# A change to a kernel

A Trainium2 kernel in Tile for eight cores. Each change is traced through the code before it is run; then its result is given, and at the end why.

## The inputs

From the reference program:

~~~python
kernel_name = 'mk_audio_tower_d1_tok_audfeat512_r4_a30714'
~~~

The reference program's inputs, by name, type and shape, before any split over the cores:

~~~text
x: bfloat16 [64, 375, 128]
L0_tok_W: bfloat16 [128, 2048]
L0_tok_b: bfloat16 [128]
L0_attn_w_qkv: bfloat16 [128, 384]
L0_attn_w_out: bfloat16 [128, 128]
L0_attn_b_out: bfloat16 [128]
L0_ffn_w1: bfloat16 [64, 128, 256]
L0_ffn_b1: bfloat16 [64, 256]
L0_ffn_w2: bfloat16 [64, 256, 128]
L0_ffn_b2: bfloat16 [64, 128]
L0_ffn_router_w: bfloat16 [128, 64]
L0_ffn_router_b: bfloat16 [64]
~~~

## The kernel

This version passes the check below.

~~~python
import numpy as np
import ml_dtypes
from concourse import mybir
BF = mybir.dt.bfloat16
F32 = mybir.dt.float32
AF = mybir.ActivationFunctionType
OP = mybir.AluOpType
AX = mybir.AxisListType
NP = 4
NT = 46
TOK = 368
E = 64
H = 256
D = 128
def input_shard_spec():
    return {"x": (("core_a", "core_b", "hbm"), None, None)}
def _consts():
    bf = ml_dtypes.bfloat16
    ident = np.eye(128, dtype=np.float32)
    kmask = np.zeros((128, 8, NT), np.float32)
    for h in range(8):
        kmask[16 * h:16 * h + 16, h, :] = 0.25
    vmask = np.zeros((128, 34), np.float32)
    vmask[0:46, 0:16] = 1.0
    vmask[46:92, 16:32] = 1.0
    vmask[0:46, 32] = 1.0
    vmask[46:92, 33] = 1.0
    allc = np.concatenate([ident, kmask.reshape(128, -1), vmask], axis=1)
    return allc.astype(bf)
def kernel(tc, ins, outs):
    nc = tc.nc
    x, out = ins["x"], outs[0]
    ctab = nc.inline_tensor(_consts(), name="ctab")
    NC_ = 128 + 8 * NT + 34
    with tc.sbuf_pool(name="big", bufs=1) as big, tc.sbuf_pool(name="wk", bufs=2) as wk:
        cst = big.tile([128, NC_], BF, name="cst")
        ident = cst[:, 0:128]
        kmask = cst[:, 128:128 + 8 * NT]
        vmask = cst[:, 128 + 8 * NT:NC_]
        X = big.tile([96, NP, 8, 128], BF, name="X")
        xT = [big.tile([128, 1032], BF, name=f"xT{j}") for j in range(NP)]
        xTv = [t[:, 0:1024].rearrange("d (r s m) -> d r s m", r=8, s=2) for t in xT]
        nc.vector.memset(X[64:96, 3, :, :], 0.0)
        for j in range(NP):
            nc.gpsimd.memset(xT[j][:, 0:1024].rearrange("d (a m) -> d a m", m=64)[:, :, 48:64], 0.0)
            nc.gpsimd.memset(xT[j][:, 1024:1032], 0.0)
        xf = x[:, :, :].flatten().rearrange("(r d) -> r d", d=128)
        def load_x(b, eng):
            j, s = divmod(b, 2)
            if b < 7:
                src = xf[375 * b:375 * b + 384, :].rearrange("(m r) d -> m r d", r=8)
                eng.dma_start(out=X[48 * s:48 * s + 48, j], in_=src)
            else:
                src = xf[375 * b:375 * b + 256, :].rearrange("(m r) d -> m r d", r=8)
                eng.dma_start(out=X[48:80, j], in_=src)
                src = xf[375 * b + 256:375 * b + 368, :].rearrange("(m r) d -> m r d", r=8)
                eng.dma_start(out=X[80:94, j], in_=src)
                src = xf[375 * b + 368:375 * b + 375, :].rearrange("(m r) d -> m r d", r=7)
                eng.dma_start(out=X[94:95, j, 0:7], in_=src)
        Wsb = big.tile([128, 2048], BF, name="Wsb")
        nc.scalar.dma_start(out=cst[:], in_=ctab[:, :])
        load_x(0, nc.sync)
        load_x(1, nc.scalar)
        for i in range(2):
            nc.sync.dma_start(out=Wsb[:, 1024 * i:1024 * i + 1024], in_=ins["L0_tok_W"][:, 1024 * i:1024 * i + 1024])
        for b in range(2, 8):
            load_x(b, nc.sync if b % 2 == 0 else nc.scalar)
        wqkv = big.tile([128, 384], BF, name="wqkv")
        nc.sync.dma_start(out=wqkv[:], in_=ins["L0_attn_w_qkv"][:, :])
        wout = big.tile([128, 128], BF, name="wout")
        nc.sync.dma_start(out=wout[:], in_=ins["L0_attn_w_out"][:, :])
        brow = big.tile([1, 2, 128], BF, name="brow")
        nc.sync.dma_start(out=brow[:, 0], in_=ins["L0_tok_b"][:].unsqueeze(0))
        nc.sync.dma_start(out=brow[:, 1], in_=ins["L0_attn_b_out"][:].unsqueeze(0))
        rw = big.tile([128, E], BF, name="rw")
        nc.sync.dma_start(out=rw[:], in_=ins["L0_ffn_router_w"][:, :])
        rbrow = big.tile([1, E], BF, name="rbrow")
        nc.sync.dma_start(out=rbrow[:], in_=ins["L0_ffn_router_b"][:].unsqueeze(0))
        b2sb = big.tile([E, D], BF, name="b2sb")
        nc.sync.dma_start(out=b2sb[:], in_=ins["L0_ffn_b2"][:, :])
        w1 = big.tile([128, E, H], BF, name="w1")
        w2 = big.tile([128, E, 2, D], BF, name="w2")
        w1d, w2d, b1d = ins["L0_ffn_w1"], ins["L0_ffn_w2"], ins["L0_ffn_b1"]
        nc.sync.dma_start(out=w1[127:128, :, :], in_=b1d[:, :].unsqueeze(0))
        lrows = []
        for k in range(8):
            lrow = wk.tile([1, 8, H], BF, name="lrow", bufs=3)
            nc.sync.dma_start(out=lrow[:], in_=w1d[8 * k:8 * k + 8, 127:128, :].rearrange("e d h -> d e h"))
            lrows.append(lrow)
            sl = slice(8 * k, 8 * k + 8)
            nc.sync.dma_start(out=w1[0:112, sl], in_=w1d[sl, 0:112, :].rearrange("e d h -> d e h"))
            nc.sync.dma_start(out=w1[112:127, sl], in_=w1d[sl, 112:127, :].rearrange("e d h -> d e h"))
            nc.sync.dma_start(out=w2[:, sl], in_=w2d[sl].rearrange("e (p c) d -> p e c d", c=2))
        ones = big.tile([1, 128], BF, name="ones")
        nc.vector.memset(ones[:], 1.0)
        nc.scalar.preload_act_table_set("natural_log_exp_and_others")
        Vbd = [big.tile([92, 2, 4, 34], BF, name=f"Vbd{j}") for j in range(NP)]
        for j in range(NP):
            nc.vector.tensor_copy(
                Vbd[j][:, :, :, 32:34].rearrange("p s g c -> p (s g) c"),
                vmask[0:92, 32:34].unsqueeze(1).to_broadcast([92, 8, 2]))
        x2 = [big.tile([128, 128], BF, name=f"x2_{j}") for j in range(NP)]
        for j in range(NP):
            nc.vector.memset(x2[j][:, 127:128], 1.0)
        rlast = big.tile([1, E], BF, name="rlast")
        nc.sync.dma_start(out=rlast[:], in_=ins["L0_ffn_router_w"][127:128, :])
        x2T = big.tile([128, NP, 2, NT], BF, name="x2T")
        h2 = [big.tile([128, 128], F32, name=f"h2_{j}") for j in range(NP)]
        lg = big.tile([128, NP, E], F32, name="lg")
        WT = big.tile([128, 16, 128], BF, name="WT")
        comb = big.tile([128, NP, E], BF, name="comb")
        combT = big.tile([E, NP, 2, NT], BF, name="combT")
        ysb = big.tile([128, NP, 2, 64], BF, name="ysb")
        nc.gpsimd.memset(ysb[:], 0.0)
        def rstd_of(mv, name):
            r = wk.tile([128, 1], F32, name=name + "l", bufs=4)
            nc.vector.tensor_scalar(r[:], mv[:, 1:2], 1e-5, None, op0=OP.add)
            r1 = wk.tile([128, 1], F32, name=name + "m", bufs=4)
            nc.scalar.activation(r1[:], r[:], AF.Ln)
            r2 = wk.tile([128, 1], F32, name=name + "e", bufs=4)
            nc.scalar.activation(r2[:], r1[:], AF.Exp, scale=-0.5)
            return r2
        with tc.psum_pool(name="ph", bufs=1) as ph, tc.psum_pool(name="pw", bufs=4) as pw:
            hps = [ph.tile([128, 128], F32, name=f"hps{j}") for j in range(NP)]
            pr = pw.tile([128, 512], F32, name="p", tag="p")
            nc.tensor.matmul(pr[:, 0:E], ones[:], rlast[:], start=True, stop=True)
            rwp = big.tile([128, E], BF, name="rwp")
            nc.vector.tensor_tensor(rwp[:], rw[:], pr[:, 0:E], op=OP.subtract)
            nc.sync.dma_start(out=rwp[127:128, :], in_=rbrow[:])
            def xpose_x(j):
                pt = pw.tile([128, 8, 96], BF, name="p", tag="p")
                for r in range(8):
                    nc.tensor.transpose(pt[:, r], X[:, j, r, :], ident[0:96, 0:96])
                pv = pt[:].rearrange("d r (s m) -> d r s m", s=2)
                nc.scalar.copy(xTv[j][:, 0:4, :, 0:48], pv[:, 0:4])
                nc.vector.tensor_copy(xTv[j][:, 4:8, :, 0:48], pv[:, 4:8])
                nc.vector.memset(xTv[j][:, 7, :, 46:47], 0.0)
            def xpose_w(i):
                pt = pw.tile([128, 4, 128], BF, name="p", tag="p")
                Wv = Wsb[:].rearrange("e (d p) -> e p d", p=16)
                for q in range(4):
                    nc.tensor.transpose(pt[:, q], Wv[:, 4 * i + q, :], ident[:, :])
                if i % 2 == 0:
                    nc.scalar.copy(WT[:, 4 * i:4 * i + 4], pt[:])
                else:
                    nc.vector.tensor_copy(WT[:, 4 * i:4 * i + 4], pt[:])
            xpose_x(0)
            for i in range(4):
                xpose_w(i)
            for j in range(1, NP):
                xpose_x(j)
            for j in range(NP):
                nc.tensor.matmul(hps[j][:], ones[:], brow[:, 0], start=True, stop=False)
                for p in range(16):
                    r, off = p % 8, p // 8
                    nc.tensor.matmul(hps[j][:], xT[j][:, 128 * r + off:128 * r + off + 128], WT[:, p], start=False, stop=(p == 15))
                st = wk.tile([128, 6], F32, name="st", bufs=4)
                nc.vector.bn_stats(st[:], hps[j][:])
                mv = wk.tile([128, 2], F32, name="mv", bufs=4)
                nc.vector.bn_aggr(mv[:], st[:])
                rs = rstd_of(mv, "a")
                hn = wk.tile([128, 128], BF, name="hn", bufs=4)
                nc.vector.tensor_scalar(hn[:], hps[j][:], mv[:, 0:1], rs[:], op0=OP.subtract, op1=OP.mult)
                pt = pw.tile([128, 128], BF, name="p", tag="p")
                nc.tensor.transpose(pt[:], hn[:], ident[:, :])
                hnT = wk.tile([128, 2, 64], BF, name="hnT", bufs=4)
                nc.scalar.copy(hnT[:].rearrange("p s n -> p (s n)"), pt[:])
                hnd = wk.tile([128, 2, 2, NT], BF, name="hnd", bufs=4)
                nc.vector.tensor_copy(
                    hnd[:], pt[:].rearrange("p (s n) -> p s n", s=2)[:, :, 0:NT].unsqueeze(2).to_broadcast([128, 2, 2, NT]))
                pq = pw.tile([128, 512], F32, name="p", tag="p")
                nc.tensor.matmul(pq[:, 0:128], wqkv[:, 0:128], hnT[:].rearrange("p s n -> p (s n)"), start=True, stop=True)
                nc.tensor.matmul(pq[:, 128:256], wqkv[:, 128:256], hnT[:].rearrange("p s n -> p (s n)"), start=True, stop=True)
                for s in range(2):
                    nc.tensor.matmul(pq[0:92, 256 + 128 * s:384 + 128 * s],
                                     hnd[:, s].rearrange("p a n -> p (a n)"),
                                     wqkv[:, 256:384], start=True, stop=True)
                qk = wk.tile([128, 256], BF, name="qk", bufs=4)
                nc.scalar.copy(qk[:], pq[:, 0:256])
                nc.vector.tensor_tensor(
                    Vbd[j][:, :, :, 0:32].rearrange("p s g c -> p (s g) c"),
                    pq[0:92, 256:512].rearrange("p (a c) -> p a c", c=32),
                    vmask[0:92, 0:32].unsqueeze(1).to_broadcast([92, 8, 32]), op=OP.mult)
                Kbd = wk.tile([128, 2, 8, NT], BF, name="Kbd", bufs=2)
                for s in range(2):
                    nc.vector.tensor_tensor(
                        Kbd[:, s],
                        qk[:, 128 + 64 * s:128 + 64 * s + NT].unsqueeze(1).to_broadcast([128, 8, NT]),
                        kmask.rearrange("p (h k) -> p h k", h=8), op=OP.mult)
                ps = pw.tile([128, 8, NT], F32, name="p", tag="p")
                for s in range(2):
                    nc.tensor.matmul(ps[64 * s:64 * s + 64].rearrange("p h k -> p (h k)"),
                                     qk[:, 64 * s:64 * s + 64], Kbd[:, s].rearrange("p h k -> p (h k)"),
                                     start=True, stop=True)
                mx = wk.tile([128, 8], F32, name="mx", bufs=4)
                nc.vector.tensor_reduce(mx[:], ps[:], op=OP.max, axis=AX.X)
                sx = wk.tile([128, 8, NT], F32, name="sx", bufs=2)
                nc.vector.tensor_tensor(sx[:], ps[:], mx[:].unsqueeze(2).to_broadcast([128, 8, NT]), op=OP.subtract)
                P = wk.tile([128, 8 * NT], BF, name="P", bufs=2)
                nc.scalar.activation(P[:], sx[:].rearrange("p h k -> p (h k)"), AF.Exp)
                pp = pw.tile([92, 4, 128], BF, name="p", tag="p")
                for g in range(4):
                    nc.tensor.transpose(pp[:, g], P[:, 92 * g:92 * g + 92], ident[:, :])
                PT = wk.tile([92, 4, 128], BF, name="PT", bufs=2)
                nc.scalar.copy(PT[:], pp[:])
                po = pw.tile([128, 4, 34], F32, name="p", tag="p")
                for s in range(2):
                    for g in range(4):
                        nc.tensor.matmul(po[64 * s:64 * s + 64, g], PT[:, g, 64 * s:64 * s + 64], Vbd[j][:, s, g],
                                         start=True, stop=True, skip_group_check=True)
                ri = wk.tile([128, 4, 2], F32, name="ri", bufs=4)
                nc.vector.reciprocal(ri[:], po[:, :, 32:34])
                on = wk.tile([128, 8, 16], BF, name="on", bufs=4)
                nc.vector.tensor_tensor(
                    on[:].rearrange("p (g a) c -> p g a c", g=4),
                    po[:, :, 0:32].rearrange("p g (a c) -> p g a c", a=2),
                    ri[:].unsqueeze(3).to_broadcast([128, 4, 2, 16]), op=OP.mult)
                pt = pw.tile([128, 128], BF, name="p", tag="p")
                nc.tensor.transpose(pt[:], on[:].rearrange("p h c -> p (h c)"), ident[:, :])
                oT = wk.tile([128, 128], BF, name="oT", bufs=4)
                nc.scalar.copy(oT[:], pt[:])
                nc.tensor.matmul(hps[j][:], ones[:], brow[:, 1], start=False, stop=False, skip_group_check=True)
                nc.tensor.matmul(hps[j][:], oT[:], wout[:], start=False, stop=True, skip_group_check=True)
                st = wk.tile([128, 6], F32, name="st2", bufs=4)
                nc.vector.bn_stats(st[:], hps[j][:])
                mv = wk.tile([128, 2], F32, name="mv2", bufs=4)
                nc.vector.bn_aggr(mv[:], st[:])
                rs = rstd_of(mv, "b")
                nc.vector.tensor_scalar(x2[j][:, 0:127], hps[j][:, 0:127], mv[:, 0:1], rs[:], op0=OP.subtract, op1=OP.mult)
                pt = pw.tile([128, 2, 64], BF, name="p", tag="p")
                nc.tensor.transpose(pt[:].rearrange("p s n -> p (s n)"), x2[j][:], ident[:, :])
                x2s = wk.tile([128, 128], BF, name="x2s", bufs=4)
                nc.scalar.copy(x2s[:], pt[:].rearrange("p s n -> p (s n)"))
                nc.vector.tensor_copy(x2T[:, j], pt[:, :, 0:NT])
                nc.scalar.copy(h2[j][:], hps[j][:])
                pl = pw.tile([128, E], F32, name="p", tag="p")
                nc.tensor.matmul(pl[:], x2s[:], rwp[:], start=True, stop=True)
                nc.vector.tensor_copy(lg[:, j], pl[:])
            lm = wk.tile([128, NP], F32, name="lm")
            nc.vector.tensor_reduce(lm[:], lg[:], op=OP.max, axis=AX.X)
            e1 = wk.tile([128, NP, E], F32, name="e1")
            nc.vector.tensor_tensor(e1[:], lg[:], lm[:].unsqueeze(2).to_broadcast([128, NP, E]), op=OP.subtract)
            nc.scalar.activation(e1[:], e1[:], AF.Exp)
            sm = wk.tile([128, NP], F32, name="sm")
            nc.vector.tensor_reduce(sm[:], e1[:], op=OP.add, axis=AX.X)
            rsm = wk.tile([128, NP], F32, name="rsm")
            nc.vector.reciprocal(rsm[:], sm[:])
            z = wk.tile([128, NP, E], F32, name="z")
            nc.vector.scalar_tensor_tensor(z[:], e1[:], -1.0, rsm[:].unsqueeze(2).to_broadcast([128, NP, E]), op0=OP.add, op1=OP.mult)
            nc.scalar.activation(z[:], z[:], AF.Exp)
            nl = wk.tile([128, NP, E], F32, name="nl")
            nc.vector.tensor_scalar(nl[:], lg[:], -1.0, None, op0=OP.mult)
            for j in range(NP):
                for rnd in range(3):
                    m8 = wk.tile([128, 8], F32, name="m8", bufs=4)
                    nc.vector.max(m8[:], nl[:, j])
                    if rnd == 2:
                        nc.vector.memset(m8[:, 6:8], 3.0e38)
                    nc.vector.match_replace(nl[:, j], m8[:], nl[:, j], -3.0e38)
            cw = wk.tile([128, NP, E], F32, name="cw")
            nc.vector.scalar_tensor_tensor(cw[:], nl[:], -1.0e38, z[:], op0=OP.is_gt, op1=OP.mult)
            cs = wk.tile([128, NP], F32, name="cs")
            nc.vector.tensor_reduce(cs[:], cw[:], op=OP.add, axis=AX.X)
            rcs = wk.tile([128, NP], F32, name="rcs")
            nc.vector.reciprocal(rcs[:], cs[:])
            nc.vector.tensor_tensor(comb[:], cw[:], rcs[:].unsqueeze(2).to_broadcast([128, NP, E]), op=OP.mult)
            pc = pw.tile([E, NP, 2, 64], BF, name="p", tag="p")
            for j in range(NP):
                nc.tensor.transpose(pc[:, j].rearrange("p s n -> p (s n)"), comb[:, j], ident[:, :])
            nc.vector.tensor_copy(combT[:].rearrange("p j s n -> p (j s) n"),
                                  pc[:, :, :, 0:NT].rearrange("p j s n -> p (j s) n"))
        with tc.psum_pool(name="py", bufs=1) as py, tc.psum_pool(name="pf", bufs=2) as pf:
            y = py.tile([128, TOK], F32, name="y")
            x2f = x2T[:].rearrange("p j s n -> p (j s n)")
            combf = combT[:].rearrange("p j s n -> p (j s n)")
            lbs = []
            for k in range(8):
                lb = wk.tile([128, 8, H], BF, name="lb", bufs=2)
                nc.gpsimd.partition_broadcast(lb[:].rearrange("p e h -> p (e h)"), lrows[k][:].rearrange("p e h -> p (e h)"))
                lbs.append(lb)
                for q in range(2):
                    sl = slice(8 * k + 4 * q, 8 * k + 4 * q + 4)
                    nc.vector.tensor_tensor(w1[0:127, sl], w1[0:127, sl], lb[0:127, 4 * q:4 * q + 4], op=OP.subtract)
            cbs = []
            for k in range(8):
                crow = wk.tile([1, 8, TOK], BF, name="crow", bufs=2)
                nc.sync.dma_start(out=crow[:], in_=combf[8 * k:8 * k + 8, :])
                cb = wk.tile([128, 8, TOK], BF, name="cb", bufs=4)
                nc.gpsimd.partition_broadcast(cb[:].rearrange("p e t -> p (e t)"), crow[:].rearrange("p e t -> p (e t)"))
                cbs.append(cb)
            nc.tensor.matmul(y[:], b2sb[:], combf, start=True, stop=False)
            for e in range(E):
                hh = pf.tile([128, 2, 512], F32, name="hh")
                for c in range(2):
                    nc.tensor.matmul(hh[:, c, 0:TOK], w1[:, e, :].rearrange("d (p c) -> d c p", c=2)[:, c], x2f,
                                     start=True, stop=True)
                g = wk.tile([128, 2, TOK], BF, name="g", bufs=6)
                nc.scalar.activation(g[:], hh[:, :, 0:TOK], AF.Gelu)
                g2 = wk.tile([128, 2, TOK], BF, name="g2", bufs=4)
                nc.vector.tensor_tensor(g2[:], g[:], cbs[e // 8][:, e % 8].unsqueeze(1).to_broadcast([128, 2, TOK]), op=OP.mult)
                for c in range(2):
                    nc.tensor.matmul(y[:], w2[:, e, c], g2[:, c], start=False, stop=(e == E - 1 and c == 1))
            nc.scalar.copy(ysb[:].rearrange("p j s n -> p (j s) n")[:, :, 0:NT], y[:].rearrange("p (a n) -> p a n", n=NT))
            po = pf.tile([128, NP, 128], BF, name="po")
            osb = big.tile([128, NP, 128], BF, name="osb")
            for j in range(NP):
                nc.tensor.transpose(po[:, j], ysb[:, j].rearrange("p s n -> p (s n)"), ident[:, :])
                nc.vector.tensor_tensor(osb[:, j], po[:, j], h2[j][:], op=OP.add)
        every = big.tile([128, 8, NP * 128], BF, name="every")
        with tc.collective(replica_groups=[list(range(8))], shared_outs=[every[:]], sems=1) as cc:
            (recv,) = cc.sems
            inc = cc.remote_dma_broadcast_einops(every[:], osb[:].rearrange("p j d -> p (j d)"), remote_sem=recv, repeat="R p f -> S p R f")
            cc.wait_inc(recv, inc, acquire=[every[:]])
        ov = out[:, :, :].rearrange("(r j s) n d -> s n r j d", r=8, j=NP) if len(out.shape) == 3 else \
            out[:, :].rearrange("(r j s n) d -> s n r j d", r=8, j=NP, s=2)
        for s in range(2):
            for r in range(8):
                (nc.sync if r % 2 else nc.scalar).dma_start(
                    out=ov[s, :, r], in_=every[64 * s:64 * s + NT, r].rearrange("n (j d) -> n j d", j=NP))
~~~

## The check

Each version is built for the chip and then run in the instruction-level simulator with its race detector on. The run must end, and the outputs must be finite and agree with the reference within bounds. A version can fail by a data race, a semaphore race, a deadlock, NaN or inf, wrong values, a read of memory that it has not written, or a refusal by the build. The simulator fills memory that was never written with NaN and refuses most reads of bytes that still belong to an earlier tile. Tile gives a tile its slot at its first write; tiles of one tag take their slots in the order in which the code first writes them, while other ready work may be reordered; a deadlock over slots is found when the kernel is built.

## Change 1, to the kernel above

~~~diff
--- before.py
+++ after.py
@@ -32,7 +32,9 @@
     x, out = ins["x"], outs[0]
     ctab = nc.inline_tensor(_consts(), name="ctab")
     NC_ = 128 + 8 * NT + 34
-    with tc.sbuf_pool(name="big", bufs=1) as big, tc.sbuf_pool(name="wk", bufs=2) as wk:
+    ET = mybir.EngineType
+    with tc.sbuf_pool(name="big", bufs=1) as big, tc.sbuf_pool(name="wk", bufs=2) as wk, \
+            tc.manual_schedule(engines={ET.PE, ET.Activation, ET.DVE, ET.Pool}):
         cst = big.tile([128, NC_], BF, name="cst")
         ident = cst[:, 0:128]
         kmask = cst[:, 128:128 + 8 * NT]
@@ -40,47 +42,43 @@
         X = big.tile([96, NP, 8, 128], BF, name="X")
         xT = [big.tile([128, 1032], BF, name=f"xT{j}") for j in range(NP)]
         xTv = [t[:, 0:1024].rearrange("d (r s m) -> d r s m", r=8, s=2) for t in xT]
-        nc.vector.memset(X[64:96, 3, :, :], 0.0)
-        for j in range(NP):
-            nc.gpsimd.memset(xT[j][:, 0:1024].rearrange("d (a m) -> d a m", m=64)[:, :, 48:64], 0.0)
-            nc.gpsimd.memset(xT[j][:, 1024:1032], 0.0)
         xf = x[:, :, :].flatten().rearrange("(r d) -> r d", d=128)
-        def load_x(b, eng):
-            j, s = divmod(b, 2)
-            if b < 7:
-                src = xf[375 * b:375 * b + 384, :].rearrange("(m r) d -> m r d", r=8)
-                eng.dma_start(out=X[48 * s:48 * s + 48, j], in_=src)
-            else:
-                src = xf[375 * b:375 * b + 256, :].rearrange("(m r) d -> m r d", r=8)
-                eng.dma_start(out=X[48:80, j], in_=src)
-                src = xf[375 * b + 256:375 * b + 368, :].rearrange("(m r) d -> m r d", r=8)
-                eng.dma_start(out=X[80:94, j], in_=src)
-                src = xf[375 * b + 368:375 * b + 375, :].rearrange("(m r) d -> m r d", r=7)
-                eng.dma_start(out=X[94:95, j, 0:7], in_=src)
         Wsb = big.tile([128, 2048], BF, name="Wsb")
-        nc.scalar.dma_start(out=cst[:], in_=ctab[:, :])
-        load_x(0, nc.sync)
-        load_x(1, nc.scalar)
-        for i in range(2):
-            nc.sync.dma_start(out=Wsb[:, 1024 * i:1024 * i + 1024], in_=ins["L0_tok_W"][:, 1024 * i:1024 * i + 1024])
-        for b in range(2, 8):
-            load_x(b, nc.sync if b % 2 == 0 else nc.scalar)
         wqkv = big.tile([128, 384], BF, name="wqkv")
-        nc.sync.dma_start(out=wqkv[:], in_=ins["L0_attn_w_qkv"][:, :])
         wout = big.tile([128, 128], BF, name="wout")
-        nc.sync.dma_start(out=wout[:], in_=ins["L0_attn_w_out"][:, :])
         brow = big.tile([1, 2, 128], BF, name="brow")
-        nc.sync.dma_start(out=brow[:, 0], in_=ins["L0_tok_b"][:].unsqueeze(0))
-        nc.sync.dma_start(out=brow[:, 1], in_=ins["L0_attn_b_out"][:].unsqueeze(0))
         rw = big.tile([128, E], BF, name="rw")
-        nc.sync.dma_start(out=rw[:], in_=ins["L0_ffn_router_w"][:, :])
         rbrow = big.tile([1, E], BF, name="rbrow")
-        nc.sync.dma_start(out=rbrow[:], in_=ins["L0_ffn_router_b"][:].unsqueeze(0))
+        rlast = big.tile([1, E], BF, name="rlast")
         b2sb = big.tile([E, D], BF, name="b2sb")
-        nc.sync.dma_start(out=b2sb[:], in_=ins["L0_ffn_b2"][:, :])
         w1 = big.tile([128, E, H], BF, name="w1")
         w2 = big.tile([128, E, 2, D], BF, name="w2")
         w1d, w2d, b1d = ins["L0_ffn_w1"], ins["L0_ffn_w2"], ins["L0_ffn_b1"]
+        def xrows(b, n):
+            return xf[375 * b:375 * b + n, :].rearrange("(m r) d -> m (r d)", r=8)
+        def load_x1(s, j):
+            nc.sync.dma_start(out=X[48 * s:48 * s + 48, j].rearrange("m r d -> m (r d)"), in_=xrows(2 * j + s, 384))
+        nc.vector.memset(X[64:96, 3, :, :], 0.0)
+        nc.scalar.dma_start(out=cst[:], in_=ctab[:, :])
+        nc.scalar.dma_start(out=Wsb[:, 0:1024], in_=ins["L0_tok_W"][:, 0:1024])
+        nc.scalar.dma_start(out=Wsb[:, 1024:2048], in_=ins["L0_tok_W"][:, 1024:2048])
+        for j in range(3):
+            load_x1(0, j)
+            load_x1(1, j)
+        load_x1(0, 3)
+        nc.sync.dma_start(out=X[48:80, 3].rearrange("m r d -> m (r d)"), in_=xrows(7, 256))
+        nc.sync.dma_start(out=X[80:94, 3].rearrange("m r d -> m (r d)"),
+                          in_=xf[2625 + 256:2625 + 368, :].rearrange("(m r) d -> m (r d)", r=8))
+        nc.sync.dma_start(out=X[94:95, 3, 0:7].rearrange("m r d -> m (r d)"),
+                          in_=xf[2625 + 368:3000, :].rearrange("(m r) d -> m (r d)", r=7))
+        nc.gpsimd.dma_start(out=brow[:, 0], in_=ins["L0_tok_b"][:].unsqueeze(0))
+        nc.gpsimd.dma_start(out=wqkv[:], in_=ins["L0_attn_w_qkv"][:, :])
+        nc.gpsimd.dma_start(out=brow[:, 1], in_=ins["L0_attn_b_out"][:].unsqueeze(0))
+        nc.gpsimd.dma_start(out=wout[:], in_=ins["L0_attn_w_out"][:, :])
+        nc.gpsimd.dma_start(out=rw[:], in_=ins["L0_ffn_router_w"][:, :])
+        nc.gpsimd.dma_start(out=rlast[:], in_=ins["L0_ffn_router_w"][127:128, :])
+        nc.gpsimd.dma_start(out=rbrow[:], in_=ins["L0_ffn_router_b"][:].unsqueeze(0))
+        nc.gpsimd.dma_start(out=b2sb[:], in_=ins["L0_ffn_b2"][:, :])
         nc.sync.dma_start(out=w1[127:128, :, :], in_=b1d[:, :].unsqueeze(0))
         lrows = []
         for k in range(8):
@@ -91,52 +89,50 @@
             nc.sync.dma_start(out=w1[0:112, sl], in_=w1d[sl, 0:112, :].rearrange("e d h -> d e h"))
             nc.sync.dma_start(out=w1[112:127, sl], in_=w1d[sl, 112:127, :].rearrange("e d h -> d e h"))
             nc.sync.dma_start(out=w2[:, sl], in_=w2d[sl].rearrange("e (p c) d -> p e c d", c=2))
+        nc.scalar.preload_act_table_set("natural_log_exp_and_others")
         ones = big.tile([1, 128], BF, name="ones")
         nc.vector.memset(ones[:], 1.0)
-        nc.scalar.preload_act_table_set("natural_log_exp_and_others")
-        Vbd = [big.tile([92, 2, 4, 34], BF, name=f"Vbd{j}") for j in range(NP)]
-        for j in range(NP):
-            nc.vector.tensor_copy(
-                Vbd[j][:, :, :, 32:34].rearrange("p s g c -> p (s g) c"),
-                vmask[0:92, 32:34].unsqueeze(1).to_broadcast([92, 8, 2]))
         x2 = [big.tile([128, 128], BF, name=f"x2_{j}") for j in range(NP)]
         for j in range(NP):
+            nc.vector.memset(xT[j][:, 0:1024].rearrange("d (a m) -> d a m", m=64)[:, :, 48:64], 0.0)
+            nc.vector.memset(xT[j][:, 1024:1032], 0.0)
             nc.vector.memset(x2[j][:, 127:128], 1.0)
-        rlast = big.tile([1, E], BF, name="rlast")
-        nc.sync.dma_start(out=rlast[:], in_=ins["L0_ffn_router_w"][127:128, :])
+        Vbd = [big.tile([92, 2, 4, 34], BF, name=f"Vbd{j}") for j in range(NP)]
+        rwp = big.tile([128, E], BF, name="rwp")
         x2T = big.tile([128, NP, 2, NT], BF, name="x2T")
         h2 = [big.tile([128, 128], F32, name=f"h2_{j}") for j in range(NP)]
-        lg = big.tile([128, NP, E], F32, name="lg")
         WT = big.tile([128, 16, 128], BF, name="WT")
-        comb = big.tile([128, NP, E], BF, name="comb")
         combT = big.tile([E, NP, 2, NT], BF, name="combT")
         ysb = big.tile([128, NP, 2, 64], BF, name="ysb")
-        nc.gpsimd.memset(ysb[:], 0.0)
-        def rstd_of(mv, name):
-            r = wk.tile([128, 1], F32, name=name + "l", bufs=4)
-            nc.vector.tensor_scalar(r[:], mv[:, 1:2], 1e-5, None, op0=OP.add)
-            r1 = wk.tile([128, 1], F32, name=name + "m", bufs=4)
-            nc.scalar.activation(r1[:], r[:], AF.Ln)
-            r2 = wk.tile([128, 1], F32, name=name + "e", bufs=4)
-            nc.scalar.activation(r2[:], r1[:], AF.Exp, scale=-0.5)
-            return r2
+        eps = big.tile([128, 1], F32, name="eps")
+        nc.vector.memset(eps[:], 1e-5)
+        lbs = {}
+        def lb_bcast(k):
+            lb = wk.tile([128, 8, H], BF, name="lb", bufs=3)
+            nc.gpsimd.partition_broadcast(lb[:].rearrange("p e h -> p (e h)"), lrows[k][:].rearrange("p e h -> p (e h)"))
+            lbs[k] = lb
+        def w1_sub(i):
+            sl = slice(4 * i, 4 * i + 4)
+            nc.vector.tensor_tensor(w1[0:127, sl], w1[0:127, sl], lbs[i // 2][0:127, 4 * (i % 2):4 * (i % 2) + 4], op=OP.subtract)
         with tc.psum_pool(name="ph", bufs=1) as ph, tc.psum_pool(name="pw", bufs=4) as pw:
             hps = [ph.tile([128, 128], F32, name=f"hps{j}") for j in range(NP)]
-            pr = pw.tile([128, 512], F32, name="p", tag="p")
-            nc.tensor.matmul(pr[:, 0:E], ones[:], rlast[:], start=True, stop=True)
-            rwp = big.tile([128, E], BF, name="rwp")
-            nc.vector.tensor_tensor(rwp[:], rw[:], pr[:, 0:E], op=OP.subtract)
-            nc.sync.dma_start(out=rwp[127:128, :], in_=rbrow[:])
-            def xpose_x(j):
-                pt = pw.tile([128, 8, 96], BF, name="p", tag="p")
-                for r in range(8):
-                    nc.tensor.transpose(pt[:, r], X[:, j, r, :], ident[0:96, 0:96])
-                pv = pt[:].rearrange("d r (s m) -> d r s m", s=2)
-                nc.scalar.copy(xTv[j][:, 0:4, :, 0:48], pv[:, 0:4])
-                nc.vector.tensor_copy(xTv[j][:, 4:8, :, 0:48], pv[:, 4:8])
-                nc.vector.memset(xTv[j][:, 7, :, 46:47], 0.0)
+            T = [dict() for _ in range(NP)]
+            def ptile(shape, dt=F32):
+                return pw.tile(shape, dt, name="p", tag="p")
+            def rstd_of(mv, nm):
+                r1 = wk.tile([128, 1], F32, name=nm + "m", bufs=4)
+                nc.scalar.activation(r1[:], mv[:, 1:2], AF.Ln, bias=eps[:])
+                r2 = wk.tile([128, 1], F32, name=nm + "e", bufs=4)
+                nc.scalar.activation(r2[:], r1[:], AF.Exp, scale=-0.5)
+                return r2
+            def stats(j, nm):
+                st = wk.tile([128, 6], F32, name=nm + "s", bufs=4)
+                nc.vector.bn_stats(st[:], hps[j][:])
+                mv = wk.tile([128, 2], F32, name=nm + "v", bufs=4)
+                nc.vector.bn_aggr(mv[:], st[:])
+                T[j]["mv"] = mv
             def xpose_w(i):
-                pt = pw.tile([128, 4, 128], BF, name="p", tag="p")
+                pt = ptile([128, 4, 128], BF)
                 Wv = Wsb[:].rearrange("e (d p) -> e p d", p=16)
                 for q in range(4):
                     nc.tensor.transpose(pt[:, q], Wv[:, 4 * i + q, :], ident[:, :])
@@ -144,33 +140,41 @@
                     nc.scalar.copy(WT[:, 4 * i:4 * i + 4], pt[:])
                 else:
                     nc.vector.tensor_copy(WT[:, 4 * i:4 * i + 4], pt[:])
-            xpose_x(0)
-            for i in range(4):
-                xpose_w(i)
-            for j in range(1, NP):
-                xpose_x(j)
-            for j in range(NP):
+            def s_x(j):
+                pt = ptile([128, 8, 96], BF)
+                for r in range(8):
+                    nc.tensor.transpose(pt[:, r], X[:, j, r, :], ident[0:96, 0:96])
+                pv = pt[:].rearrange("d r (s m) -> d r s m", s=2)
+                nc.scalar.copy(xTv[j][:, 0:4, :, 0:48], pv[:, 0:4])
+                nc.vector.tensor_copy(xTv[j][:, 4:8, :, 0:48], pv[:, 4:8])
+                nc.vector.memset(xTv[j][:, 7, :, 46:47], 0.0)
+            def s_patch(j):
                 nc.tensor.matmul(hps[j][:], ones[:], brow[:, 0], start=True, stop=False)
                 for p in range(16):
-                    r, off = p % 8, p // 8
-                    nc.tensor.matmul(hps[j][:], xT[j][:, 128 * r + off:128 * r + off + 128], WT[:, p], start=False, stop=(p == 15))
-                st = wk.tile([128, 6], F32, name="st", bufs=4)
-                nc.vector.bn_stats(st[:], hps[j][:])
-                mv = wk.tile([128, 2], F32, name="mv", bufs=4)
-                nc.vector.bn_aggr(mv[:], st[:])
-                rs = rstd_of(mv, "a")
+                    o = 128 * (p % 8) + p // 8
+                    nc.tensor.matmul(hps[j][:], xT[j][:, o:o + 128], WT[:, p], start=False, stop=(p == 15))
+            def s_ln1(j):
+                stats(j, "a")
+            def s_rs1(j):
+                T[j]["rs"] = rstd_of(T[j]["mv"], "a")
+            def s_hn(j):
                 hn = wk.tile([128, 128], BF, name="hn", bufs=4)
-                nc.vector.tensor_scalar(hn[:], hps[j][:], mv[:, 0:1], rs[:], op0=OP.subtract, op1=OP.mult)
-                pt = pw.tile([128, 128], BF, name="p", tag="p")
-                nc.tensor.transpose(pt[:], hn[:], ident[:, :])
-                hnT = wk.tile([128, 2, 64], BF, name="hnT", bufs=4)
-                nc.scalar.copy(hnT[:].rearrange("p s n -> p (s n)"), pt[:])
+                nc.vector.tensor_scalar(hn[:], hps[j][:], T[j]["mv"][:, 0:1], T[j]["rs"][:], op0=OP.subtract, op1=OP.mult)
+                T[j]["hn"] = hn
+            def s_hnT(j):
+                pt = ptile([128, 128], BF)
+                nc.tensor.transpose(pt[:], T[j]["hn"][:], ident[:, :])
+                hnT = wk.tile([128, 128], BF, name="hnT", bufs=4)
+                nc.scalar.copy(hnT[:], pt[:])
                 hnd = wk.tile([128, 2, 2, NT], BF, name="hnd", bufs=4)
                 nc.vector.tensor_copy(
                     hnd[:], pt[:].rearrange("p (s n) -> p s n", s=2)[:, :, 0:NT].unsqueeze(2).to_broadcast([128, 2, 2, NT]))
-                pq = pw.tile([128, 512], F32, name="p", tag="p")
-                nc.tensor.matmul(pq[:, 0:128], wqkv[:, 0:128], hnT[:].rearrange("p s n -> p (s n)"), start=True, stop=True)
-                nc.tensor.matmul(pq[:, 128:256], wqkv[:, 128:256], hnT[:].rearrange("p s n -> p (s n)"), start=True, stop=True)
+                T[j]["hnT"], T[j]["hnd"] = hnT, hnd
+            def s_qkv(j):
+                hnT, hnd = T[j]["hnT"], T[j]["hnd"]
+                pq = ptile([128, 512])
+                nc.tensor.matmul(pq[:, 0:128], wqkv[:, 0:128], hnT[:], start=True, stop=True)
+                nc.tensor.matmul(pq[:, 128:256], wqkv[:, 128:256], hnT[:], start=True, stop=True)
                 for s in range(2):
                     nc.tensor.matmul(pq[0:92, 256 + 128 * s:384 + 128 * s],
                                      hnd[:, s].rearrange("p a n -> p (a n)"),
@@ -181,13 +185,18 @@
                     Vbd[j][:, :, :, 0:32].rearrange("p s g c -> p (s g) c"),
                     pq[0:92, 256:512].rearrange("p (a c) -> p a c", c=32),
                     vmask[0:92, 0:32].unsqueeze(1).to_broadcast([92, 8, 32]), op=OP.mult)
+                T[j]["qk"] = qk
+            def s_kbd(j):
+                qk = T[j]["qk"]
                 Kbd = wk.tile([128, 2, 8, NT], BF, name="Kbd", bufs=2)
-                for s in range(2):
-                    nc.vector.tensor_tensor(
-                        Kbd[:, s],
-                        qk[:, 128 + 64 * s:128 + 64 * s + NT].unsqueeze(1).to_broadcast([128, 8, NT]),
-                        kmask.rearrange("p (h k) -> p h k", h=8), op=OP.mult)
-                ps = pw.tile([128, 8, NT], F32, name="p", tag="p")
+                nc.vector.tensor_tensor(
+                    Kbd[:],
+                    qk[:, 128:256].rearrange("p (s n) -> p s n", s=2)[:, :, 0:NT].unsqueeze(2).to_broadcast([128, 2, 8, NT]),
+                    kmask.rearrange("p (h k) -> p h k", h=8).unsqueeze(1).to_broadcast([128, 2, 8, NT]), op=OP.mult)
+                T[j]["Kbd"] = Kbd
+            def s_S(j):
+                qk, Kbd = T[j]["qk"], T[j]["Kbd"]
+                ps = ptile([128, 8, NT])
                 for s in range(2):
                     nc.tensor.matmul(ps[64 * s:64 * s + 64].rearrange("p h k -> p (h k)"),
                                      qk[:, 64 * s:64 * s + 64], Kbd[:, s].rearrange("p h k -> p (h k)"),
@@ -196,14 +205,21 @@
                 nc.vector.tensor_reduce(mx[:], ps[:], op=OP.max, axis=AX.X)
                 sx = wk.tile([128, 8, NT], F32, name="sx", bufs=2)
                 nc.vector.tensor_tensor(sx[:], ps[:], mx[:].unsqueeze(2).to_broadcast([128, 8, NT]), op=OP.subtract)
+                T[j]["sx"] = sx
+            def s_exp(j):
                 P = wk.tile([128, 8 * NT], BF, name="P", bufs=2)
-                nc.scalar.activation(P[:], sx[:].rearrange("p h k -> p (h k)"), AF.Exp)
-                pp = pw.tile([92, 4, 128], BF, name="p", tag="p")
+                nc.scalar.activation(P[:], T[j]["sx"][:].rearrange("p h k -> p (h k)"), AF.Exp)
+                T[j]["P"] = P
+            def s_PT(j):
+                pp = ptile([92, 4, 128], BF)
                 for g in range(4):
-                    nc.tensor.transpose(pp[:, g], P[:, 92 * g:92 * g + 92], ident[:, :])
+                    nc.tensor.transpose(pp[:, g], T[j]["P"][:, 92 * g:92 * g + 92], ident[:, :])
                 PT = wk.tile([92, 4, 128], BF, name="PT", bufs=2)
                 nc.scalar.copy(PT[:], pp[:])
-                po = pw.tile([128, 4, 34], F32, name="p", tag="p")
+                T[j]["PT"] = PT
+            def s_PV(j):
+                PT = T[j]["PT"]
+                po = ptile([128, 4, 34])
                 for s in range(2):
                     for g in range(4):
                         nc.tensor.matmul(po[64 * s:64 * s + 64, g], PT[:, g, 64 * s:64 * s + 64], Vbd[j][:, s, g],
@@ -215,105 +231,163 @@
                     on[:].rearrange("p (g a) c -> p g a c", g=4),
                     po[:, :, 0:32].rearrange("p g (a c) -> p g a c", a=2),
                     ri[:].unsqueeze(3).to_broadcast([128, 4, 2, 16]), op=OP.mult)
-                pt = pw.tile([128, 128], BF, name="p", tag="p")
-                nc.tensor.transpose(pt[:], on[:].rearrange("p h c -> p (h c)"), ident[:, :])
+                T[j]["on"] = on
+            def s_oT(j):
+                pt = ptile([128, 128], BF)
+                nc.tensor.transpose(pt[:], T[j]["on"][:].rearrange("p h c -> p (h c)"), ident[:, :])
                 oT = wk.tile([128, 128], BF, name="oT", bufs=4)
                 nc.scalar.copy(oT[:], pt[:])
+                T[j]["oT"] = oT
+            def s_out(j):
                 nc.tensor.matmul(hps[j][:], ones[:], brow[:, 1], start=False, stop=False, skip_group_check=True)
-                nc.tensor.matmul(hps[j][:], oT[:], wout[:], start=False, stop=True, skip_group_check=True)
-                st = wk.tile([128, 6], F32, name="st2", bufs=4)
-                nc.vector.bn_stats(st[:], hps[j][:])
-                mv = wk.tile([128, 2], F32, name="mv2", bufs=4)
-                nc.vector.bn_aggr(mv[:], st[:])
-                rs = rstd_of(mv, "b")
-                nc.vector.tensor_scalar(x2[j][:, 0:127], hps[j][:, 0:127], mv[:, 0:1], rs[:], op0=OP.subtract, op1=OP.mult)
-                pt = pw.tile([128, 2, 64], BF, name="p", tag="p")
+                nc.tensor.matmul(hps[j][:], T[j]["oT"][:], wout[:], start=False, stop=True, skip_group_check=True)
+            def s_ln2(j):
+                stats(j, "b")
+            def s_rs2(j):
+                T[j]["rs"] = rstd_of(T[j]["mv"], "b")
+            def s_x2(j):
+                nc.vector.tensor_scalar(x2[j][:, 0:127], hps[j][:, 0:127], T[j]["mv"][:, 0:1], T[j]["rs"][:], op0=OP.subtract, op1=OP.mult)
+            def s_x2T(j):
+                pt = ptile([128, 2, 64], BF)
                 nc.tensor.transpose(pt[:].rearrange("p s n -> p (s n)"), x2[j][:], ident[:, :])
                 x2s = wk.tile([128, 128], BF, name="x2s", bufs=4)
                 nc.scalar.copy(x2s[:], pt[:].rearrange("p s n -> p (s n)"))
                 nc.vector.tensor_copy(x2T[:, j], pt[:, :, 0:NT])
+                T[j]["x2s"] = x2s
+            def s_logit(j):
+                pl = ptile([128, E])
+                nc.tensor.matmul(pl[:], T[j]["x2s"][:], rwp[:], start=True, stop=True)
+                nm = wk.tile([128, 1], F32, name="nm", bufs=4)
+                nc.vector.tensor_reduce(nm[:], pl[:], op=OP.max, axis=AX.X, negate=True)
+                nl = wk.tile([128, E], F32, name="nl", bufs=4)
+                nc.vector.tensor_scalar(nl[:], pl[:], -1.0, None, op0=OP.mult)
+                T[j].update(nm=nm, nl=nl)
+            def s_e1(j):
+                e1 = wk.tile([128, E], F32, name="e1", bufs=4)
+                sm = wk.tile([128, 1], F32, name="sm", bufs=4)
+                nc.scalar.activation(e1[:], T[j]["nl"][:], AF.Exp, scale=-1.0, bias=T[j]["nm"][:], accum_out=sm[:])
+                T[j].update(e1=e1, sm=sm)
+            def s_r1(j):
+                r1 = wk.tile([128, 1], F32, name="r1", bufs=4)
+                nc.vector.reciprocal(r1[:], T[j]["sm"][:])
+                r2 = wk.tile([128, 1], F32, name="r2", bufs=4)
+                nc.vector.tensor_scalar(r2[:], r1[:], -1.0, None, op0=OP.mult)
+                T[j].update(r1=r1, r2=r2)
+            def s_e2(j):
+                z = wk.tile([128, E], F32, name="z", bufs=4)
+                nc.scalar.activation(z[:], T[j]["e1"][:], AF.Exp, scale=T[j]["r1"][:], bias=T[j]["r2"][:])
                 nc.scalar.copy(h2[j][:], hps[j][:])
-                pl = pw.tile([128, E], F32, name="p", tag="p")
-                nc.tensor.matmul(pl[:], x2s[:], rwp[:], start=True, stop=True)
-                nc.vector.tensor_copy(lg[:, j], pl[:])
-            lm = wk.tile([128, NP], F32, name="lm")
-            nc.vector.tensor_reduce(lm[:], lg[:], op=OP.max, axis=AX.X)
-            e1 = wk.tile([128, NP, E], F32, name="e1")
-            nc.vector.tensor_tensor(e1[:], lg[:], lm[:].unsqueeze(2).to_broadcast([128, NP, E]), op=OP.subtract)
-            nc.scalar.activation(e1[:], e1[:], AF.Exp)
-            sm = wk.tile([128, NP], F32, name="sm")
-            nc.vector.tensor_reduce(sm[:], e1[:], op=OP.add, axis=AX.X)
-            rsm = wk.tile([128, NP], F32, name="rsm")
-            nc.vector.reciprocal(rsm[:], sm[:])
-            z = wk.tile([128, NP, E], F32, name="z")
-            nc.vector.scalar_tensor_tensor(z[:], e1[:], -1.0, rsm[:].unsqueeze(2).to_broadcast([128, NP, E]), op0=OP.add, op1=OP.mult)
-            nc.scalar.activation(z[:], z[:], AF.Exp)
-            nl = wk.tile([128, NP, E], F32, name="nl")
-            nc.vector.tensor_scalar(nl[:], lg[:], -1.0, None, op0=OP.mult)
-            for j in range(NP):
+                T[j]["z"] = z
+            def s_top(j):
+                nl = T[j]["nl"]
                 for rnd in range(3):
                     m8 = wk.tile([128, 8], F32, name="m8", bufs=4)
-                    nc.vector.max(m8[:], nl[:, j])
+                    nc.vector.max(m8[:], nl[:])
                     if rnd == 2:
                         nc.vector.memset(m8[:, 6:8], 3.0e38)
-                    nc.vector.match_replace(nl[:, j], m8[:], nl[:, j], -3.0e38)
-            cw = wk.tile([128, NP, E], F32, name="cw")
-            nc.vector.scalar_tensor_tensor(cw[:], nl[:], -1.0e38, z[:], op0=OP.is_gt, op1=OP.mult)
-            cs = wk.tile([128, NP], F32, name="cs")
-            nc.vector.tensor_reduce(cs[:], cw[:], op=OP.add, axis=AX.X)
-            rcs = wk.tile([128, NP], F32, name="rcs")
-            nc.vector.reciprocal(rcs[:], cs[:])
-            nc.vector.tensor_tensor(comb[:], cw[:], rcs[:].unsqueeze(2).to_broadcast([128, NP, E]), op=OP.mult)
-            pc = pw.tile([E, NP, 2, 64], BF, name="p", tag="p")
+                    nc.vector.match_replace(nl[:], m8[:], nl[:], -3.0e38)
+            def s_comb(j):
+                cw = wk.tile([128, E], F32, name="cw", bufs=2)
+                cs = wk.tile([128, 1], F32, name="cs", bufs=4)
+                nc.vector.scalar_tensor_tensor(cw[:], T[j]["nl"][:], -1.0e38, T[j]["z"][:], op0=OP.is_gt, op1=OP.mult, accum_out=cs[:])
+                rc = wk.tile([128, 1], F32, name="rc", bufs=4)
+                nc.vector.reciprocal(rc[:], cs[:])
+                cmb = wk.tile([128, E], BF, name="cmb", bufs=4)
+                nc.vector.tensor_scalar(cmb[:], cw[:], rc[:], None, op0=OP.mult)
+                pc = ptile([E, 2, 64], BF)
+                nc.tensor.transpose(pc[:].rearrange("p s n -> p (s n)"), cmb[:], ident[:, :])
+                nc.vector.tensor_copy(combT[:, j], pc[:, :, 0:NT])
+            s_x(0)
+            xpose_w(0)
+            xpose_w(1)
+            s_x(1)
+            xpose_w(2)
+            xpose_w(3)
             for j in range(NP):
-                nc.tensor.transpose(pc[:, j].rearrange("p s n -> p (s n)"), comb[:, j], ident[:, :])
-            nc.vector.tensor_copy(combT[:].rearrange("p j s n -> p (j s) n"),
-                                  pc[:, :, :, 0:NT].rearrange("p j s n -> p (j s) n"))
-        with tc.psum_pool(name="py", bufs=1) as py, tc.psum_pool(name="pf", bufs=2) as pf:
+                nc.vector.tensor_copy(
+                    Vbd[j][:, :, :, 32:34].rearrange("p s g c -> p (s g) c"),
+                    vmask[0:92, 32:34].unsqueeze(1).to_broadcast([92, 8, 2]))
+            pr = ptile([128, E])
+            nc.tensor.matmul(pr[:], ones[:], rlast[:], start=True, stop=True)
+            nc.vector.tensor_tensor(rwp[:], rw[:], pr[:], op=OP.subtract)
+            nc.gpsimd.dma_start(out=rwp[127:128, :], in_=rbrow[:])
+            nc.gpsimd.memset(ysb[:], 0.0)
+            lb_bcast(0)
+            lb_bcast(1)
+            stages = [s_patch, s_ln1, s_rs1, s_hn, s_hnT, s_qkv, s_kbd, s_S, s_exp, s_PT, s_PV, s_oT, s_out,
+                      s_ln2, s_rs2, s_x2, s_x2T, s_logit, s_e1, s_r1, s_e2, s_top, s_comb]
+            SK = 2
+            order = sorted(((k + SK * j, j, k) for k in range(len(stages)) for j in range(NP)))
+            extra = {4: lambda: s_x(2), 6: lambda: s_x(3)}
+            s_x(2)
+            s_x(3)
+            done = set()
+            nsub = 0
+            for key, j, k in order:
+                stages[k](j)
+                if j == NP - 1 and k in (8, 13, 17):
+                    w1_sub(nsub)
+                    nsub += 1
+        x2f = x2T[:].rearrange("p j s n -> p (j s n)")
+        combf = combT[:].rearrange("p j s n -> p (j s n)")
+        every = big.tile([128, 8, NP * 128], BF, name="every")
+        NPE = 8
+        LAG = 3
+        with tc.psum_pool(name="py", bufs=1) as py, tc.psum_pool(name="pf", bufs=3) as pf:
             y = py.tile([128, TOK], F32, name="y")
-            x2f = x2T[:].rearrange("p j s n -> p (j s n)")
-            combf = combT[:].rearrange("p j s n -> p (j s n)")
-            lbs = []
-            for k in range(8):
-                lb = wk.tile([128, 8, H], BF, name="lb", bufs=2)
-                nc.gpsimd.partition_broadcast(lb[:].rearrange("p e h -> p (e h)"), lrows[k][:].rearrange("p e h -> p (e h)"))
-                lbs.append(lb)
-                for q in range(2):
-                    sl = slice(8 * k + 4 * q, 8 * k + 4 * q + 4)
-                    nc.vector.tensor_tensor(w1[0:127, sl], w1[0:127, sl], lb[0:127, 4 * q:4 * q + 4], op=OP.subtract)
-            cbs = []
-            for k in range(8):
+            G = {}
+            cbs = {}
+            def cb_bcast(k):
                 crow = wk.tile([1, 8, TOK], BF, name="crow", bufs=2)
                 nc.sync.dma_start(out=crow[:], in_=combf[8 * k:8 * k + 8, :])
-                cb = wk.tile([128, 8, TOK], BF, name="cb", bufs=4)
+                cb = wk.tile([128, 8, TOK], BF, name="cb", bufs=3)
                 nc.gpsimd.partition_broadcast(cb[:].rearrange("p e t -> p (e t)"), crow[:].rearrange("p e t -> p (e t)"))
-                cbs.append(cb)
+                cbs[k] = cb
             nc.tensor.matmul(y[:], b2sb[:], combf, start=True, stop=False)
-            for e in range(E):
-                hh = pf.tile([128, 2, 512], F32, name="hh")
-                for c in range(2):
-                    nc.tensor.matmul(hh[:, c, 0:TOK], w1[:, e, :].rearrange("d (p c) -> d c p", c=2)[:, c], x2f,
-                                     start=True, stop=True)
-                g = wk.tile([128, 2, TOK], BF, name="g", bufs=6)
-                nc.scalar.activation(g[:], hh[:, :, 0:TOK], AF.Gelu)
-                g2 = wk.tile([128, 2, TOK], BF, name="g2", bufs=4)
-                nc.vector.tensor_tensor(g2[:], g[:], cbs[e // 8][:, e % 8].unsqueeze(1).to_broadcast([128, 2, TOK]), op=OP.mult)
-                for c in range(2):
-                    nc.tensor.matmul(y[:], w2[:, e, c], g2[:, c], start=False, stop=(e == E - 1 and c == 1))
+            for i in range(E + LAG):
+                if i < E:
+                    e = i
+                    hh = pf.tile([128, 2, 512], F32, name="hh")
+                    for c in range(2):
+                        nc.tensor.matmul(hh[:, c, 0:TOK], w1[:, e, :].rearrange("d (p c) -> d c p", c=2)[:, c], x2f,
+                                         start=True, stop=True)
+                    g = wk.tile([128, 2, TOK], BF, name="g", bufs=6)
+                    nc.scalar.activation(g[:], hh[:, :, 0:TOK], AF.Gelu)
+                    G[e] = g
+                if i % 8 == 0 and i // 8 + 1 < 8:
+                    cb_bcast(i // 8 + 1)
+                if i % 8 == 4 and i // 8 + 2 < 8:
+                    lb_bcast(i // 8 + 2)
+                if i % 4 == 2 and nsub < 16:
+                    w1_sub(nsub)
+                    nsub += 1
+                if i >= LAG:
+                    e = i - LAG
+                    g = G.pop(e)
+                    g2 = wk.tile([128, 2, TOK], BF, name="g2", bufs=4)
+                    if e < NPE:
+                        cp = py.tile([128, TOK], F32, name="cp")
+                        nc.tensor.matmul(cp[:], ident[0:E, e:e + 1].to_broadcast([E, 128]), combf, start=True, stop=True)
+                        cbe = cp[:]
+                    else:
+                        cbe = cbs[e // 8][:, e % 8]
+                    nc.vector.tensor_tensor(g2[:], g[:], cbe.unsqueeze(1).to_broadcast([128, 2, TOK]), op=OP.mult)
+                    for c in range(2):
+                        nc.tensor.matmul(y[:], w2[:, e, c], g2[:, c], start=False, stop=(e == E - 1 and c == 1))
+            osb = big.tile([128, NP, 128], BF, name="osb")
+            po = pf.tile([128, NP, 128], BF, name="po", tag="hh")
             nc.scalar.copy(ysb[:].rearrange("p j s n -> p (j s) n")[:, :, 0:NT], y[:].rearrange("p (a n) -> p a n", n=NT))
-            po = pf.tile([128, NP, 128], BF, name="po")
-            osb = big.tile([128, NP, 128], BF, name="osb")
             for j in range(NP):
                 nc.tensor.transpose(po[:, j], ysb[:, j].rearrange("p s n -> p (s n)"), ident[:, :])
+            for j in range(NP):
                 nc.vector.tensor_tensor(osb[:, j], po[:, j], h2[j][:], op=OP.add)
-        every = big.tile([128, 8, NP * 128], BF, name="every")
         with tc.collective(replica_groups=[list(range(8))], shared_outs=[every[:]], sems=1) as cc:
             (recv,) = cc.sems
             inc = cc.remote_dma_broadcast_einops(every[:], osb[:].rearrange("p j d -> p (j d)"), remote_sem=recv, repeat="R p f -> S p R f")
             cc.wait_inc(recv, inc, acquire=[every[:]])
-        ov = out[:, :, :].rearrange("(r j s) n d -> s n r j d", r=8, j=NP) if len(out.shape) == 3 else \
-            out[:, :].rearrange("(r j s n) d -> s n r j d", r=8, j=NP, s=2)
+        ov = out[:, :, :].rearrange("(a s) n d -> s n a d", s=2) if len(out.shape) == 3 else \
+            out[:, :].rearrange("(a s n) d -> s n a d", s=2, n=NT)
+        ev = every[:].rearrange("p r (j d) -> p (r j) d", d=128)
         for s in range(2):
-            for r in range(8):
-                (nc.sync if r % 2 else nc.scalar).dma_start(
-                    out=ov[s, :, r], in_=every[64 * s:64 * s + NT, r].rearrange("n (j d) -> n j d", j=NP))
+            nc.sync.dma_start(out=ov[s, 0:32], in_=ev[64 * s:64 * s + 32])
+            nc.scalar.dma_start(out=ov[s, 32:NT], in_=ev[64 * s + 32:64 * s + NT])
~~~

### Trace

1. Hunks in diff order.
(a) `tc.manual_schedule(engines={PE, Activation, DVE, Pool})` fixes program order on four engines; SP is not in the set.
(b) Input DMAs are regrouped by queue; X loads use merged `(r d)` patterns; small weights move to the Pool queue.
(c) xT pad memsets move to DVE; `eps` is new; `lg` and `comb` are dropped; `lb_bcast` and `w1_sub` become helpers; `lb` gets bufs=3.
(d) The attention body becomes 23 stages skewed by 2, and Kbd is built by one instruction.
(e) The router runs per j, with `negate=True`, `accum_out`, and pointer scale and bias.
(f) In the FFN, `hh` has bufs=3, LAG is 3, `cp` is a PE broadcast for e<8, `cb` has bufs=3, and `po` takes tag `hh`.
(g) The output goes out in four DMAs.

2. X loads. Does the merged pattern cover the same bytes? `xrows(b, n)` takes n rows from 375b as n/8 partitions of 1024 contiguous elements, and `X[48*s:48*s+48, j]` is 1024 contiguous elements per partition. For b=6, rows 2250..2633 lie inside 3000. For b=7, partitions 48..79 take 256 rows, 80..93 take 112 and 94 takes 7, ending at row 3000. The rest of partition 94 and all of 95 are zero from `memset(X[64:96, 3, :, :], 0.0)`, which precedes the loads. Every byte transposed by `s_x(3)` is written.

3. xT. The memsets write columns 48:64 of each 64-group and 1024:1032; `s_x` writes 0:48 of each group. The largest patch slice starts at o=128*7+1=897 and ends at 1025, inside 1032. All four `s_x` calls precede the stages, and `extra` and `done` have no effect.

4. Names filled before use. `rwp` is written by the subtract, then row 127 by `nc.gpsimd.dma_start(out=rwp[127:128, :], in_=rbrow[:])`, before `s_logit`. Vbd columns 32:34 are written before the stage loop, and 0:32 in `s_qkv`, before `s_PV`. `eps` is memset before `s_rs1`. `ysb` is memset on Pool before the final copy.

5. Stage order and slots. Keys are k+2j: first s_patch(0), then s_ln1(0); at key 2, s_rs1(0) and s_patch(1); at key 8, s_exp(0), kbd(1), hnT(2) and ln1(3); last s_comb(3) at key 28. Does any bufs=2 tile outlive its slot? Kbd(j) is written at 6+2j and last read at 7+2j; Kbd(j+2) comes at 10+2j. sx, P and PT also live one stage. The others have four slots for four j, and the "a" and "b" statistics have separate tags. Each `p` tile has all its readers in its own stage, so the release for tile n+4 lies earlier in program order. In-order engines cannot cycle here.

6. PSUM. First scope: four hps plus four `p` is 8 banks. Second: y 1, cp 1, hh 3×2 = 6, total 8; `po` is 1024 bytes in an hh slot. Do interleaved groups clear one another? As the Trainium skill's PSUM page says, `first_mm` clears the bits of a whole bank across the written quadrants. Each hps tile has its own bank, and so do y and cp, so `start=True` on cp cannot touch y. `s_out` continues with `start=False` in its own bank, as its bits still stand.

7. Router arithmetic. nl = -logit and nm = -max through `negate=True`. Then e1 = exp(-1·nl + nm) = exp(logit-max), with sm as its sum. r1 = 1/sm and r2 = -r1, so z = exp(e1·r1 - r1), equal to the old exp((e1-1)·rsm). Are pointer scale, bias and accumulator legal together? The Trainium skill's activation-table page allows bias and scale as per-partition SBUF pointers, and sums fp32 results along the free dimension for the accumulator. `s_top` overwrites nl at k=21, after `s_e1` at k=18.
For `scalar_tensor_tensor(..., accum_out=cs[:])`, the sum of cw is needed. No printed line names the reduction, and the Trainium skill does not say which it is here; this stays a small residue of risk.

8. Kbd in one instruction. Output is [128,2,8,46]; qk has steps 64,0,1 over (2,8,46); kmask has step 0 over s. Three free dimensions, both inputs starting at partition 0. The values equal the old two-instruction form.

9. w1 subtraction. In the stages, j=3 at k=8, 13, 17 issues subs 0, 1, 2 on lbs[0], lbs[0], lbs[1], both broadcast earlier. In the FFN, i=2 issues sub 3 (lbs[1]), i=6 sub 4 (lbs[2], made at i=4), i=14 sub 6 (lbs[3], made at 12), and i=50 sub 15 (lbs[7], made at 44). Sub m is issued at i=4m-10, before expert 4m. All sixteen are issued. lb(3) at i=12 reuses lb(0), whose readers are subs 0 and 1, long issued.

10. SP against Pool. lrow has three slots, so lrow(5) waits for the broadcast of lrow(2), which Pool issues at i=4. Before that, at i=0, Pool must run `cb_bcast(1)`, which needs crow(1) from SP. lrow(5) precedes crow(1) in the code; does SP hold crow behind it? That would close a cycle: SP on Pool, Pool on crow, crow on SP. But SP is missing from the `engines` set, and tile order binds within a tag. crow(1) has another tag and a free slot, so as ready work it may pass the blocked lrow(5), as may the w1 and w2 loads. Pool then runs cb(1), lb(2), and lrow(5) follows. The later pair, crow(2) at i=8 with lrow(6) freed by lb(3) at i=12, resolves alike. The point rests on the scheduler keeping freedom on SP.

11. FFN trips. At i=0: hh(0), Gelu, cb(1). At i=3: hh(3) reuses hh(0) after Gelu(0); e=0 makes cp, g2 and two y matmuls. At i=11: e=8 uses cbs[1]; e<8 never touches the absent cbs[0]. At i=24: cb(4) reuses cb(1), last read at i=18 for e=15. At i=66: e=63 uses cbs[7], made at i=48, and stops y. g has six slots and at most four are live. No allocation precedes its release.

12. cp. `ident[0:E, e:e+1].to_broadcast([E,128])` is a 64×128 stationary operand with column e's 1.0 in row e, so cp is combf row e on all 128 partitions, exact for bf16 values. Step 0 lies inside the weight-load step range on the TensorE page. The multiply has one PSUM input (cp) and one SBUF input (g), within the one-PSUM-input rule.

13. Space. lb grows 4096 bytes and hnT stays the same size; cb falls 5888, and the router's [128,4,64] fp32 pairs shrink to single-row tiles, with lg and comb gone. The sum is below the earlier one.

14. Output. a=4r+j matches `(r j)` in `ev`, and batch index 2a+s equals the old (r j s). Rows 0:32 and 32:46 from partitions 64s onward cover all 46. `every` keeps its own allocation, and the collective lines are unchanged.

15. Weighing. No definite fault was found. The riskiest new access is crow(1) behind lrow(5) on SP, closed by the engine set that omits SP; the accumulator of step 7 comes next. The forecast is a pass, with deadlock the leading alternative.

Verdict before the run: it passes the check (chance of passing: 76 in 100).

### Result

The version passed the check.

## Why change 1 passed

A near version deadlocked:

~~~text
concourse.bass_interp.DeadlockException: Deadlock detected!
Tile lrow_166 (needed by I-167, InstDMACopy from kernel.py::86) is waiting for a slot of tag 'lrow' (without tag= or offset=, a tile's tag is its name) of pool 'wk' (bufs=3); all of that tag's slots are held by lrow_151, lrow_156, lrow_161.
If the tiles on a line above must be live at the same time, raise bufs= for their tag or give some of them another tag.
Core 0, ins I-168, InstDMACopy from kernel.py::89 deadlocked waiting for instruction I-167, InstDMACopy from kernel.py::86 to start in instruction I-168
[cut]
~~~

From that version to this one:

~~~diff
--- before.py
+++ after.py
@@ -35,5 +35,5 @@
     ET = mybir.EngineType
     with tc.sbuf_pool(name="big", bufs=1) as big, tc.sbuf_pool(name="wk", bufs=2) as wk, \
-            tc.manual_schedule(engines={ET.PE, ET.Activation, ET.DVE, ET.Pool, ET.SP}):
+            tc.manual_schedule(engines={ET.PE, ET.Activation, ET.DVE, ET.Pool}):
         cst = big.tile([128, NC_], BF, name="cst")
         ident = cst[:, 0:128]
~~~

The riskiest place is the set in `engines={ET.PE, ET.Activation, ET.DVE, ET.Pool}`, which leaves SP out. The code writes eight `lrow` tiles, with three slots, on `nc.sync` ahead of every `crow` load. The sixth (k=5) needs the slot of k=2, released only by `lb_bcast(2)`, which Pool issues at i=4. Pool's program order puts `cb_bcast(1)` (i=0) first, and its broadcast needs a `crow` that SP loads. With SP free to reorder, that `crow` load, a different tag with a free slot, can pass the blocked `lrow` load, so Pool advances and slots are freed.

The near version differs only by `ET.SP` in the set. SP then keeps program order: SP waits on Pool, and Pool on SP. Its message fits: `lrow_166` waits, all three slots are held by `lrow_151`, `lrow_156` and `lrow_161`, and I-168, another DMA copy, waits for I-167 to start. The message does not name the Pool side; that `lrow_166` is k=5 and the partner is `crow` is likely, from the code, since `lb_bcast(0)` and `lb_bcast(1)` come before the experts and free two slots.

The rule comes from the code and message: an engine in the set issues in written order, so a slot wait there holds everything behind it.

On a chip. No chip run of this version is shown, and a pass in the simulator leaves that open.

The trace in hindsight. The forecast was right, and step 10 decided it: it found the SP and Pool cycle and the omission that opens it. The near run supports its reading of the engine set, which had rested on the scheduler's behaviour.

Step 5 has two false statements. "ln1(3)" at key 8 is wrong: j=3 gives k=2, which is `s_rs1`. "The others have four slots for four j" is wrong for `cw`, which has bufs=2, and for `m8`, of which each j writes three; their uses stay inside `s_comb` and `s_top`, so nothing follows.

Step 7 left the reduction of `accum_out` on `scalar_tensor_tensor` open; the pass settles it for the simulator only.

To carry over. When a kernel's engines are put under manual scheduling, check each engine in the set for loads that wait on a slot which another in-order engine frees only after consuming a later load of the first.
